# A change to a kernel

A Trainium2 kernel in raw Bass. Each change is traced through the code before it is run; then its result is given, and at the end why.

## The inputs

From the reference program:

~~~python
kernel_name = 'mk_gnn_preln_d1_gnn_r32_bf7e59'
~~~

The reference program's inputs, by name, type and shape:

~~~text
x: float32 [3125, 128]
src: int32 [103125]
dst: int32 [103125]
L0_gnn_Wq: float32 [2, 128, 128]
L0_gnn_bq: float32 [2, 128]
L0_gnn_Wk: float32 [2, 128, 128]
L0_gnn_bk: float32 [2, 128]
L0_gnn_Wv: float32 [2, 128, 128]
L0_gnn_bv: float32 [2, 128]
L0_gnn_Wo: float32 [2, 128, 128]
L0_gnn_bo: float32 [2, 128]
L0_gnn_Wpos: float32 [2, 128, 128]
L0_gnn_bpos: float32 [2, 128]
L0_gnn_Wdeg: float32 [2, 1, 128]
L0_gnn_bdeg: float32 [2, 128]
L0_gnn_ln1_g: float32 [2, 128]
L0_gnn_ln1_b: float32 [2, 128]
L0_gnn_ln2_g: float32 [2, 128]
L0_gnn_ln2_b: float32 [2, 128]
L0_gnn_W1: float32 [2, 128, 512]
L0_gnn_b1: float32 [2, 512]
L0_gnn_W2: float32 [2, 512, 128]
L0_gnn_b2: float32 [2, 128]
~~~

## The kernel

This version passes the check below. Parts that the changes do not touch are left out, as marked.

~~~python
from contextlib import ExitStack
import numpy as np
import concourse.bass as bass
from concourse import mybir
F32 = mybir.dt.float32
BF16 = mybir.dt.bfloat16
I32 = mybir.dt.int32
U32 = mybir.dt.uint32
U8 = mybir.dt.uint8
ALU = mybir.AluOpType
ACT = mybir.ActivationFunctionType
AX = mybir.AxisListType.X
ENG = mybir.EngineType
P = 128
N, D, H, L, FF = 3125, 128, 8, 2, 512
HD = D // H
E = 103125
BLOCKS = -(-N // P)
NP = BLOCKS * P
TAIL = N - (BLOCKS - 1) * P
TILES = -(-E // P)
G = 4
RING = 8
OH = 4
STEPS = TILES - 1 + BLOCKS
GROUPS = -(-STEPS // G)
STEPS_P = GROUPS * G
TILES_P = STEPS_P - (BLOCKS - 1)
SC = -(-STEPS_P // P)
TC = -(-TILES_P // P)
BODY = 4
BODIES = GROUPS // BODY
FC = FF // P
STEP_CONSTS = 8
CONSTS = 22
KV = 2 * D
AGG = D + H
LO = 64
HI = NP // LO
RANKED = BLOCKS - 1
CHUNK_SIZES = (3, 3, 3, 3, 3, 3, 3, 2, 2)
CHUNKS = [(sum(CHUNK_SIZES[:c]), size) for c, size in enumerate(CHUNK_SIZES)]
NCH = len(CHUNKS)
CB = max(CHUNK_SIZES)
def ready(c):
    last = CHUNKS[c][0] + CHUNKS[c][1]
    return GROUPS if last == BLOCKS else -(-(last * (STEPS_P - 2) // RANKED) // G)
READY = [ready(c) for c in range(NCH)]
BASE = [r + 1 for r in READY]
HT = 52
HSTEPS = -(-TILES // HT)
HE = HSTEPS * HT
W_POS, W_QKV, W_O, W_1, W_2 = 0, D, 4 * D, 5 * D, 5 * D + FF
W_COLS = W_2 + FC * D
V_G1, V_B1, V_G2, V_B2, V_POS, V_DEG, V_FF = range(W_COLS, W_COLS + 7)
W_ALL = V_FF + FC
R_QKV, R_O, R_2 = 0, 3 * D, 4 * D
R_ALL = 5 * D
DVE_NORM, DVE_O, DVE_LN2, DVE_Y, DVE_LN1, DVE_POS, DVE_QKV, DVE_SCORES, DVE_Q2, DVE_LOOP, DVE_Q3 = 0, 2, 4, 9, 11, 13, 14, 16, 17, 18, 19
PE_OUT, PE_O, PE_LN2, PE_FF, PE_Y, PE_LN1, PE_POS, PE_QKV = 1, 2, 5, 6, 8, 12, 13, 14
ACT_OUT, ACT_STD2, ACT_LN2, ACT_FF, ACT_STD1, ACT_LN1, ACT_Q1, ACT_LOOP, ACT_Q2 = 1, 3, 5, 6, 10, 12, 16, 17, 18
SP_OUT, SP_TABLE = 10, 16
SLOTS = BASE[-1] + DVE_Q3 + 1
def step_of(n):
    return n // GROUPS, n % GROUPS
def gathers(n):
    return min(G, STEPS - n % GROUPS * G)
def landed(n):
    return 16 * sum(gathers(k) for k in range(n % RING, n + 1, RING))
def blocks_by(c):
    return CHUNKS[c][0] + CHUNKS[c][1]
def turn_numbers():
    turns, used = {}, [0] * 8
    def use(phase, c, what, k):
        turns[phase, c, what] = (k, used[k])
        used[k] += 1
    for c in range(NCH):
        use(0, c, "ln1", 1 + 2 * (c % 2))
        use(0, c, "pos", 4 + c % 2)
        for j in range(CHUNKS[c][1]):
            use(0, c, f"p{j}", 6 + (CHUNKS[c][0] + j) % 2)
    for phase in range(1, L + 1):
        for s in range(SLOTS):
            for c in range(NCH):
                a, b = (4, 6) if c == NCH - 1 else (3, 1) if c == NCH - 2 else (1, 3)
                at = s - BASE[c]
                if at == PE_OUT:
                    use(phase, c, "out", a)
                elif at == PE_O:
                    use(phase, c, "o", b)
                elif at == PE_LN2:
# ... lines 92 to 97 left out
                if phase < L:
# ... lines 99 to 102 left out
                    elif at == PE_QKV:
                        use(phase, c, "p0", a)
                        use(phase, c, "p1", b)
                    elif at == PE_QKV + 1 and CHUNKS[c][1] == 3:
                        use(phase, c, "p2", a)
    return turns
TURN = turn_numbers()
def build(nc, x_in, src_flat, src_tiles, dst_tiles, dst_last, weights, rows, wdeg_in, out):
    with ExitStack() as ctx:
        def sb(name, shape, dt=F32):
            return ctx.enter_context(nc.sbuf_tensor(name, shape, dt))
        def sem(name):
            return ctx.enter_context(nc.semaphore(name))
        bank = [ctx.enter_context(nc.psum_tensor(f"bank{i}", [P, 512], F32)) for i in range(8)]
        kv_table = [nc.dram_tensor(f"kv_table{l}", [NP, KV], F32, kind="Internal").ap() for l in range(L)]
        rel_table = nc.dram_tensor("rel_table", [SC * P, P], BF16, kind="Internal").ap()
# ... lines 119 to 125 left out
        w = [sb(f"w{l}", [P, W_ALL]) for l in range(L)]
        row = [sb(f"row{l}", [P, R_ALL]) for l in range(L)]
        wdeg = sb("wdeg", [1, L, D])
        pos_bias = sb("pos_bias", [P, L])
        x0 = sb("x0", [P, BLOCKS, D])
        x = sb("x", [P, BLOCKS, D])
        xn = sb("xn", [P, 2, CB, D])
        xnT = sb("xnT", [P, 2, CB * P])
        qkv = sb("qkv", [P, 2, CB, 3 * D])
        hT = sb("hT", [P, FC, CB * P])
        qp = sb("qp", [P, BLOCKS, 3, D], BF16)
        qres = sb("qres", [P, 2, CB, D])
        agg = sb("agg", [P, BLOCKS, AGG])
        stats = sb("stats", [P, BLOCKS, 6])
        mv = sb("mv", [P, BLOCKS, 2])
        std = sb("std", [P, BLOCKS])
        rstd = sb("rstd", [P, BLOCKS])
        shift = sb("shift", [P, BLOCKS])
        x_sums = sb("x_sums", [P, 2, BLOCKS])
        loop_prod = sb("loop_prod", [P, CB, D])
        loop_att = sb("loop_att", [P, BLOCKS * H])
        loop_nan = sb("loop_nan", [P, BLOCKS * H], U8)
        rsum = sb("rsum", [P, BLOCKS, H])
        degrow = sb("degrow", [1, NP])
        rel = sb("rel", [P, SC * P])
        srcidx = sb("srcidx", [P, SC * P], U32)
        rankrow = sb("rankrow", [1, SC * P], I32)
        relT = sb("relT", [P, 2, BODY, G * P], BF16)
        apart = sb("apart", [P, G * P], BF16)
        kvr = sb("kvr", [P, RING, G, KV])
        onehot = sb("onehot", [P, OH, G, P])
        onehotT = sb("onehotT", [P, 2, G, P], BF16)
        prod = sb("prod", [P, G, D])
        att = sb("att", [P, 2, G * H])
        attc = sb("attc", [P, 2, G * H])
        attnan = sb("attnan", [P, 2, G * H], U8)
        msg = sb("msg", [P, 2, G, AGG])
        last_i = sb("last_i", [P, TC], I32)
        last_f = sb("last_f", [P, TC])
        thr = sb("thr", [P, BLOCKS - 1])
        below = sb("below", [P, BLOCKS - 1, TC])
        count = sb("count", [P, BLOCKS - 1])
        first = sb("first", [P, BLOCKS + 1])
        number = sb("number", [P, BLOCKS])
        number128 = sb("number128", [P, BLOCKS])
        pinned = sb("pinned", [P, BLOCKS])
        size = sb("size", [P, BLOCKS])
        key = sb("key", [P, BLOCKS])
        smaller = sb("smaller", [P, BLOCKS, BLOCKS])
        sized = sb("sized", [P, BLOCKS, BLOCKS])
        rank = sb("rank", [P, BLOCKS])
        begin = sb("begin", [P, BLOCKS])
        end = sb("end", [P, BLOCKS])
        ahead = sb("ahead", [P, BLOCKS])
        perm = sb("perm", [P, BLOCKS])
        permrow = sb("permrow", [1, BLOCKS], I32)
        stepno = sb("stepno", [P, SC])
        ended = sb("ended", [P, SC, BLOCKS])
        inside = sb("inside", [P, SC, BLOCKS])
        steprank = sb("steprank", [P, SC])
        block128 = sb("block128", [P, SC])
        tile_f = sb("tile_f", [P, SC])
        tileno = sb("tileno", [P, SC], U32)
        rankT = sb("rankT", [SC, P], I32)
        half_of = sb("half_of", [HI, BLOCKS])
        halfno = sb("halfno", [HI, 1])
# ... lines 192 to 199 left out
        degR = sb("degR", [HI, LO])
        src_nat = qkv[:].rearrange("p u b c -> p (u b c)")[:, 0:HE].bitcast(I32)
        spare = agg[:].rearrange("p b c -> p (b c)")
        low_i = spare[:, 0:HE].bitcast(I32)
        high_i = spare[:, HE:2 * HE].bitcast(I32)
        squares = agg[:, :, 0:D]
        spare = qp[:].rearrange("p b k c -> p (b k c)")
        low = spare[:, 0:HE]
        high = spare[:, HE:2 * HE]
        oh_low = spare[:, 2 * HE:2 * HE + 2 * LO * HT].rearrange("p (u n t) -> p u n t", u=2, t=HT)
        spare = kvr[:].rearrange("p r g c -> p (r g c)")
        step_dst, step_src = (spare[:, k * SC * P:(k + 1) * SC * P].bitcast(I32) for k in range(2))
        step_dst_f, step_src_f = (spare[:, k * SC * P:(k + 1) * SC * P] for k in (2, 3))
        xn_all = spare[:, 0:NP].rearrange("p (b c) -> p b c", c=D)
        spare_bf = spare[:, 4 * SC * P:].bitcast(BF16)
        digit = spare_bf[:, 0:LO * HT].rearrange("p (n t) -> p n t", t=HT)
        oh_high = spare_bf[:, LO * HT:(LO + 2 * HI) * HT].rearrange("p (u n t) -> p u n t", u=2, t=HT)
        rel_bf = prod[:].rearrange("p j d -> p (j d)")[:, 0:SC * P // 2].bitcast(BF16)
        s_x = sem("s_x")
        s_last = sem("s_last")
# ... lines 220 to 232 left out
        s_halfperm = sem("s_halfperm")
        s_rows = sem("s_rows")
        s_rows_f = sem("s_rows_f")
        s_rowsT_ps = sem("s_rowsT_ps")
# ... lines 237 to 262 left out
        s_xn_all = sem("s_xn_all")
# ... lines 264 to 268 left out
        s_rsum = sem("s_rsum")
        s_norm = sem("s_norm")
        s_var2 = sem("s_var2")
        s_std2 = sem("s_std2")
        s_rstd2 = sem("s_rstd2")
        s_xn2 = sem("s_xn2")
        s_var1 = sem("s_var1")
        s_std1 = sem("s_std1")
        s_rstd1 = sem("s_rstd1")
        s_xn1 = sem("s_xn1")
        s_q1 = sem("s_q1")
        s_r1 = sem("s_r1")
        s_q2 = sem("s_q2")
        s_q3 = sem("s_q3")
        s_table = [sem(f"s_table{u}") for u in range(2)]
        s_loop_att = sem("s_loop_att")
        s_loop_ex = sem("s_loop_ex")
        s_agg0 = sem("s_agg0")
        s_out = sem("s_out")
        s_rel_bf = sem("s_rel_bf")
        s_rel_table = sem("s_rel_table")
        s_relT = [sem(f"s_relT{u}") for u in range(2)]
        s_apart = sem("s_apart")
        s_kv = [sem(f"s_kv{r}") for r in range(RING)]
        s_oh = sem("s_oh")
        s_ohT = sem("s_ohT")
        s_qe = sem("s_qe")
        s_prod = sem("s_prod")
        s_att = sem("s_att")
        s_clip = sem("s_clip")
        s_attc = sem("s_attc")
        s_ex = sem("s_ex")
        s_den = sem("s_den")
        s_msg = sem("s_msg")
        s_agg_ps = sem("s_agg_ps")
        s_agg = sem("s_agg")
        def blocks_of(t, c):
            b0, nb = CHUNKS[c]
            return t[:, b0:b0 + nb, :]
        def bank_blocks(phase, c, what):
            return bank[TURN[phase, c, what][0]][:, 0:CHUNKS[c][1] * D].rearrange("p (b c) -> p b c", c=D)
        def bank_cols(phase, c, what):
            return bank[TURN[phase, c, what][0]][:, 0:CHUNKS[c][1] * P]
        def full(phase, c, what):
            k, before = TURN[phase, c, what]
            return s_full[k], before + 1
        def read(phase, c, what):
            k, before = TURN[phase, c, what]
            return s_read[k], before + 1
        def buffer(phase, c):
            return (phase * NCH + c) % 2
        def stored(m):
            return 16 * sum(CHUNKS[k % NCH][1] for k in range(m % 2, m + 1, 2))
        def last_p(c):
            return f"p{CHUNKS[c][1] - 1}"
        def agg_bank(n, j):
            return bank[4 + 2 * (n % 2) + j // 2][:, j % 2 * AGG:(j % 2 + 1) * AGG]
        ex = bank[0][:, G * H:2 * G * H]
        iota_ps = bank[0][:, P:2 * P]
        b2_ps = bank[0][:, 2 * P:3 * P]
        bo_ps = bank[0][:, 3 * P:4 * P]
        def read_ranks(engine, n):
            g = n % GROUPS
            return nc.values_load_multi_w_load_instructions(rankrow[0:1, g * G:(g + 1) * G], engines=(engine,), min_val=0, max_val=BLOCKS - 1,
                                                            skip_runtime_bounds_check_because="a count of the blocks whose steps have ended")[1]
        def read_perm(engine, b0, nb, top=BLOCKS - 1):
            return nc.values_load_multi_w_load_instructions(permrow[0:1, b0:b0 + nb], engines=(engine,), min_val=0, max_val=top,
                                                            skip_runtime_bounds_check_because="the number of the block that has a rank")[1]
        program = ctx.enter_context(nc.Block())
        @program.sync
        def _(sp):
            sp.dma_start(last_i[:], dst_last).then_inc(s_last, 16)
            sp.dma_start(src_nat, src_flat).then_inc(s_src, 16)
            for l in range(L):
                sp.dma_start(w[l][:], weights[l]).then_inc(s_w, 16)
                sp.dma_start(row[l][:], rows[l:l + 1, :].broadcast_to([P, R_ALL])).then_inc(s_w, 16)
            sp.dma_start(wdeg[:], wdeg_in).then_inc(s_w, 16)
            sp.wait_ge(s_perm, 1)
            by_block = x_in.rearrange("(b p) c -> p b c", p=P)
            for b0, nb in CHUNKS:
                for j, b in enumerate(read_perm(ENG.SP, b0, nb)):
                    sp.dma_start(x0[:, b0 + j:b0 + j + 1, :], by_block[:, bass.ds(b, 1), :]).then_inc(s_x, 16)
            sp.wait_ge(s_rankT, 1)
            sp.dma_start(rankrow[0:1, :].rearrange("a (c i) -> a c i", i=P), rankT[:].rearrange("c (a i) -> c a i", a=1)).then_inc(s_rankrow, 16)
            sp.wait_ge(s_rel_bf, 1)
            sp.dma_start(rel_table.rearrange("(c p) e -> p c e", p=P), rel_bf.rearrange("p (c e) -> p c e", e=P)).then_inc(s_rel_table, 16)
            sp.wait_ge(s_rel_table, 16)
            def rel_rows(body):
                if body >= 2:
                    sp.wait_ge(s_ohT, (body - 1) * BODY)
                steps = body % BODIES * BODY * G
                sp.dma_start(relT[:, body % 2, :, :].rearrange("p r c -> p (r c)"),
                             rel_table[steps:steps + BODY * G, :].rearrange("(a s) e -> a (s e)", a=1).broadcast_to([P, BODY * G * P])).then_inc(s_relT[body % 2], 16)
            rel_rows(0)
            rel_rows(1)
            sp.wait_ge(s_degR, 1)
            sp.dma_start(degrow[0:1, :].rearrange("a (c i) -> a c i", i=LO), degR[:].rearrange("c (a i) -> c a i", a=1)).then_inc(s_degrow, 16)
            def store_table(l, c):
                b0, nb = CHUNKS[c]
                blocks = read_perm(ENG.SP, b0, nb)
                sp.wait_ge(*read(l, c, last_p(c)))
                table = kv_table[l].rearrange("(b p) c -> p b c", p=P)
                for j, b in enumerate(blocks):
                    sp.dma_start(table[:, bass.ds(b, 1), :], qkv[:, buffer(l, c), j:j + 1, D:3 * D]).then_inc(s_table[buffer(l, c)], 16)
            def store_out(c):
                b0, nb = CHUNKS[c]
                ranks = read_perm(ENG.SP, b0, min(nb, RANKED - b0), RANKED - 1)
                sp.wait_ge(*read(L, c, "y"))
                by_block = out[0:RANKED * P, :].rearrange("(b p) c -> p b c", p=P)
                for j, b in enumerate(ranks):
                    sp.dma_start(by_block[:, bass.ds(b, 1), :], x[:, b0 + j:b0 + j + 1, :]).then_inc(s_out, 16)
                if blocks_by(c) == BLOCKS:
                    sp.dma_start(out[RANKED * P:N, :], x[0:TAIL, RANKED, :]).then_inc(s_out, 16)
            for c in range(NCH):
                store_table(0, c)
            for l in range(L):
                for s in range(SLOTS):
                    if s < GROUPS and s % BODY == 2 and l * BODIES + s // BODY + 2 < L * BODIES:
                        rel_rows(l * BODIES + s // BODY + 2)
                    for c in range(NCH):
                        if l + 1 < L and s - BASE[c] == SP_TABLE:
                            store_table(l + 1, c)
                        if l + 1 == L and s - BASE[c] == SP_OUT:
                            store_out(c)
            sp.wait_ge(s_out, 16 * BLOCKS)
        @program.gpsimd
        def _(pool):
            def iota(t, pattern, base, per_partition=0):
                pool.iota(t, pattern, base=base, channel_multiplier=per_partition, allow_small_or_imprecise_dtypes=True).then_inc(s_const, 1)
            iota(thr[:], [[P, BLOCKS - 1]], P)
            iota(number[:], [[1, BLOCKS]], 0)
            iota(pinned[:, 0:RANKED], [[1, RANKED]], 0)
            iota(stepno[:], [[P, SC]], 0, 1)
            pool.memset(pinned[:, RANKED:BLOCKS], 1e6).then_inc(s_const, 1)
            pool.memset(first[:, 0:1], 0.0).then_inc(s_const, 1)
            pool.memset(first[:, BLOCKS:BLOCKS + 1], float(TILES_P - 1)).then_inc(s_const, 1)
            pool.memset(ones[:], 1.0).then_inc(s_const, 1)
            pool.memset(ident[:], 0.0).then_inc(s_const, 1)
            iota(number128[:], [[P, BLOCKS]], 0)
            iota(digit, [[1, LO], [0, HT]], 0)
            iota(iota_free[:], [[1, P]], 0)
            for t, value in ((valid, 1.0), (half_of, 1.0), (eps, 1e-5), (zeros, 0.0)):
                pool.memset(t[:], value).then_inc(s_const, 1)
            iota(minus_p[:], [[0, 1]], 0, -1)
# ... lines 413 to 419 left out
            pool.wait_ge(s_tileno, 1)
            for rows_of, tiles in ((step_dst, dst_tiles), (step_src, src_tiles)):
                for c in range(SC):
                    pool.indirect_dma_start(rows_of[:, c * P:(c + 1) * P], None, tiles, bass.IndirectOffsetOnAxis(ap=tileno[:, c:c + 1], axis=0)).then_inc(s_rows, 16)
            pool.wait_ge(s_rows, 16 * 2 * SC)
            pool.tensor_copy(step_dst_f, step_dst).then_inc(s_rows_f, 1)
            pool.tensor_copy(step_src_f, step_src).then_inc(s_rows_f, 1)
            pool.wait_ge(s_rows_f, 1)
            pool.wait_ge(s_block128, 1)
            by_step = step_dst_f.rearrange("p (c e) -> p c e", e=P)
            pool.tensor_tensor(by_step, by_step, block128[:].unsqueeze(2).broadcast_to([P, SC, P]), ALU.subtract).then_inc(s_rows_f, 1)
            pool.wait_ge(s_rows_f, 3)
            pool.tensor_copy(rel_bf, step_dst_f).then_inc(s_rel_bf, 1)
            pool.wait_ge(s_w, 16 * (2 * L + 1))
            pool.wait_ge(s_relu, BLOCKS)
            pool.tensor_tensor(x0[:], x0[:], row[L - 1][:, R_2:R_2 + D].unsqueeze(1).broadcast_to([P, BLOCKS, D]), ALU.add).then_inc(s_x0, 1)
            pool.wait_ge(s_xn_all, BLOCKS)
            pool.tensor_tensor(x[:], x[:], row[0][:, R_O:R_O + D].unsqueeze(1).broadcast_to([P, BLOCKS, D]), ALU.add).then_inc(s_bo, 1)
            pool.wait_ge(s_rowsT, 4)
            for n in range(L * GROUPS):
                l, g = step_of(n)
                if g == 0:
                    for u in range(2):
                        pool.wait_ge(s_table[((l + 1) * NCH - 1 - u) % 2], stored((l + 1) * NCH - 1 - u))
                if n >= RING:
                    pool.wait_ge(s_msg, n - RING + 1)
                for j in range(gathers(n)):
                    step = g * G + j
                    pool.indirect_dma_start(kvr[:, n % RING, j, :], None, kv_table[l], bass.IndirectOffsetOnAxis(ap=srcidx[:, step:step + 1], axis=0)).then_inc(s_kv[n % RING], 16)
        @program.tensor
        def _(pe):
# ... lines 451 to 454 left out
            def hist_step(k, buf, start=False, stop=False):
                pe.wait_ge(s_hist_oh, k + 1)
                for t in range(HT):
                    mm = pe.matmul(bank[2][0:LO, 0:HI], oh_low[:, buf, :, t], oh_high[:, buf, :, t], start=start and t == 0, stop=stop and t == HT - 1)
                mm.then_inc(s_hist_mm, 1)
            def turn_rows(which, k):
                rows_f = (step_dst_f, step_src_f)[which]
                for c in range(k * 4, min(SC, (k + 1) * 4)):
                    mm = pe.transpose(bank[4 + 2 * which + k][:, c % 4 * P:(c % 4 + 1) * P], rows_f[:, c * P:(c + 1) * P], ident[:])
                mm.then_inc(s_rowsT_ps, 1)
            for k in range(HSTEPS):
                hist_step(k, k % 2, start=k == 0, stop=k == HSTEPS - 1)
                if k == 3:
                    pe.wait_ge(s_steprank, 1)
                    pe.transpose(bank[1][0:SC, 0:P], steprank[:], ident[:]).then_inc(s_rankT_ps, 1)
                if k == HSTEPS - 6:
                    pe.wait_ge(s_rows_f, 3)
                    for which in range(2):
                        for half in range(2):
                            turn_rows(which, half)
            pe.wait_ge(s_deg, 1)
            pe.transpose(bank[2][0:HI, 0:LO], deg[:], ident[0:LO, 0:LO]).then_inc(s_degT_ps, 1)
# ... lines 477 to 481 left out
            def claim(phase, c, what):
                k, before = TURN[phase, c, what]
                if before:
                    pe.wait_ge(s_read[k], before)
            def turn(phase, c, which):
# ... lines 487 to 490 left out
                elif phase:
                    pe.wait_ge(s_xn1, (phase - 1) * BLOCKS + blocks_by(c))
                else:
                    pe.wait_ge(s_xn_all, blocks_by(c))
                claim(phase, c, which)
                b0, nb = CHUNKS[c]
                for j in range(nb):
                    source = xn[:, buffer(phase, c), j, :] if phase else xn_all[:, b0 + j, :]
                    mm = pe.transpose(bank_cols(phase, c, which)[:, j * P:(j + 1) * P], source, ident[:])
                mm.then_inc(full(phase, c, which)[0], 1)
            def pos(phase, c):
                pe.wait_ge(*read(phase, c, "ln1"))
                claim(phase, c, "pos")
                b0, nb = CHUNKS[c]
                o = bank_cols(phase, c, "pos")
                pe.matmul(o, w[phase][:, W_POS:W_POS + D], xnT[:, buffer(phase, c), 0:nb * P], start=True, stop=False)
                pe.matmul(o, wdeg[0:1, phase, :], degrow[0:1, b0 * P:(b0 + nb) * P], start=False, stop=True).then_inc(full(phase, c, "pos")[0], 1)
            def project(phase, c, j):
                pe.wait_ge(*read(phase, c, "pos"))
                claim(phase, c, f"p{j}")
                k = TURN[phase, c, f"p{j}"][0]
                pe.matmul(bank[k][:, 0:3 * D], xnT[:, buffer(phase, c), j * P:(j + 1) * P], w[phase][:, W_QKV:W_QKV + 3 * D], start=True, stop=True).then_inc(s_full[k], 1)
            def attention_out(phase, c):
                l = phase - 1
                pe.wait_ge(*read(phase, c, "out"))
                claim(phase, c, "o")
                for j in range(CHUNKS[c][1]):
                    mm = pe.matmul(bank_blocks(phase, c, "o")[:, j, :], xnT[:, buffer(phase, c), j * P:(j + 1) * P], w[l][:, W_O:W_O + D], start=True, stop=True)
                mm.then_inc(full(phase, c, "o")[0], 1)
            def hidden(phase, c, f):
                l = phase - 1
                pe.wait_ge(*read(phase, c, "ln2"))
                claim(phase, c, f"f{f}")
                pe.matmul(bank_cols(phase, c, f"f{f}"), w[l][:, W_1 + f * P:W_1 + (f + 1) * P], xnT[:, buffer(phase, c), 0:CHUNKS[c][1] * P], start=True, stop=True).then_inc(full(phase, c, f"f{f}")[0], 1)
            def ff_out(phase, c, blocks, done):
                l = phase - 1
                if 0 in blocks:
                    pe.wait_ge(*read(phase, c, f"f{FC - 2}"))
                    pe.wait_ge(*read(phase, c, f"f{FC - 1}"))
                    claim(phase, c, "y")
                for j in blocks:
                    for f in range(FC):
                        mm = pe.matmul(bank_blocks(phase, c, "y")[:, j, :], hT[:, f, j * P:(j + 1) * P], w[l][:, W_2 + f * D:W_2 + (f + 1) * D], start=f == 0, stop=f == FC - 1)
                if done:
                    mm.then_inc(full(phase, c, "y")[0], 1)
            def dense_parts(phase, s):
                for c in range(NCH):
# ... lines 538 to 550 left out
                    elif at == PE_Y:
                        ff_out(phase, c, range(2), nb == 2)
                    elif at == PE_Y + 1 and nb == 3:
                        ff_out(phase, c, range(2, 3), True)
                    if phase < L:
# ... lines 556 to 559 left out
                        elif at == PE_QKV:
                            project(phase, c, 0)
                            project(phase, c, 1)
                        elif at == PE_QKV + 1 and nb == 3:
                            project(phase, c, 2)
            def edge_q(n):
                ranks = read_ranks(ENG.PE, n)
                pe.wait_ge(s_ohT, n + 1)
                if n:
                    pe.wait_ge(s_prod, n)
                for j in range(G):
                    for part in range(3):
                        mm = pe.matmul(bank[2][:, j * D:(j + 1) * D], onehotT[:, n % 2, j, :],
                                       qp[:, bass.ds(ranks[j], 1), part, :].rearrange("p a c -> p (a c)"), start=part == 0, stop=part == 2)
                mm.then_inc(s_qe, 1)
            def edge_sum(n):
                pe.wait_ge(s_msg, n + 1)
                pe.wait_ge(s_den, n + 1)
                pe.wait_ge(s_oh, n + 1)
                for j in range(G):
                    mm = pe.matmul(agg_bank(n, j), onehot[:, n % OH, j, :], msg[:, n % 2, j, :], start=True, stop=True)
                mm.then_inc(s_agg_ps, 1)
# ... lines 582 to 595 left out
            for l in range(L):
                pe.wait_ge(s_q3, (l + 1) * NCH)
                edge_q(l * GROUPS)
                for s in range(SLOTS):
                    n = l * GROUPS + s
                    if s + 1 < GROUPS:
                        edge_q(n + 1)
                    if 1 <= s <= GROUPS:
                        edge_sum(n - 1)
                    dense_parts(l + 1, s)
        @program.scalar
        def _(act):
            def root_var(s_var, var, source, target, s_done):
                act.wait_ge(s_var, var)
                act.activation(target, source, ACT.Sqrt, bias=eps[:]).then_inc(s_done, 1)
# ... lines 611 to 613 left out
            act.copy(high, high_i).then_inc(s_digits, 1)
            act.wait_ge(s_const, CONSTS)
            act.wait_ge(s_x, 16 * BLOCKS)
            for b in range(BLOCKS):
                act.activation(x[:, b, :], x0[:, b, :], ACT.Identity, accum_out=x_sums[:, 0, b:b + 1]).then_inc(s_sums_in, 1)
            act.wait_ge(s_mean_in, 1)
            for b in range(BLOCKS):
                act.activation(x[:, b, :], x0[:, b, :], ACT.Square, bias=shift[:, b:b + 1], accum_out=x_sums[:, 1, b:b + 1]).then_inc(s_sums_in, 1)
            root_var(s_var_in, 1, mv[:, :, 1], std[:], s_std)
            act.wait_ge(s_shift, 1)
            for b in range(BLOCKS):
                act.activation(x[:, b, :], x0[:, b, :], ACT.Relu, bias=shift[:, b:b + 1], scale=rstd[:, b:b + 1], accum_out=x_sums[:, 0, b:b + 1]).then_inc(s_relu, 1)
            act.wait_ge(s_relu, BLOCKS)
            act.wait_ge(s_digits, 2)
            for b in range(BLOCKS):
                act.activation(squares[:, b, :], x[:, b, :], ACT.Square, accum_out=x_sums[:, 1, b:b + 1]).then_inc(s_squares, 1)
            root_var(s_var0, 1, mv[:, :, 1], std[:], s_std)
            for which, table in enumerate((rel, srcidx)):
                for k in range(2):
                    act.wait_ge(s_rowsT_ps, 2 * which + k + 1)
                    cols = slice(k * 4 * P, min(SC, (k + 1) * 4) * P)
                    act.copy(table[:, cols], bank[4 + 2 * which + k][:, 0:cols.stop - cols.start]).then_inc(s_rowsT, 1)
            act.wait_ge(s_rowsT, 4)
            act.wait_ge(s_rel_bf, 1)
            act.wait_ge(s_shift, 2)
            for b in range(BLOCKS):
                act.activation(xn_all[:, b, :], x[:, b, :], ACT.Identity, bias=shift[:, b:b + 1], scale=rstd[:, b:b + 1]).then_inc(s_xn_all, 1)
            act.wait_ge(s_degsum_ps, 1)
            act.activation(degstd[:], bank[0][:, 0:1], ACT.Sqrt, scale=1.0 / (N - 1)).then_inc(s_degstd, 1)
            def untranspose(phase, c, which):
                act.wait_ge(*full(phase, c, which))
                if phase == 0 and c >= 2:
                    act.wait_ge(*full(0, c - 2, last_p(c - 2)))
                target = xnT[:, buffer(phase, c), 0:CHUNKS[c][1] * P]
                s_done = read(phase, c, which)[0]
                if which == "out":
                    act.copy(target, bank_cols(phase, c, which)).then_inc(s_done, 1)
                elif which == "ln2":
                    wl = w[phase - 1]
                    act.activation(target, bank_cols(phase, c, which), ACT.Identity, bias=wl[:, V_B2:V_B2 + 1], scale=wl[:, V_G2:V_G2 + 1]).then_inc(s_done, 1)
                else:
                    wl = w[phase]
                    act.activation(target, bank_cols(phase, c, which), ACT.Identity, bias=wl[:, V_B1:V_B1 + 1], scale=wl[:, V_G1:V_G1 + 1]).then_inc(s_done, 1)
            def q_first(phase, c):
                act.wait_ge(*read(phase, c, last_p(c)))
                act.copy(blocks_of(qp[:, :, 0, :], c), qkv[:, buffer(phase, c), 0:CHUNKS[c][1], 0:D]).then_inc(s_q1, 1)
            def q_second(phase, c):
                act.wait_ge(s_r1, phase * NCH + c + 1)
                act.copy(blocks_of(qp[:, :, 1, :], c), qres[:, buffer(phase, c), 0:CHUNKS[c][1], :]).then_inc(s_q2, 1)
            def loop_exp(phase, c):
                b0, nb = CHUNKS[c]
                act.wait_ge(s_loop_att, phase * NCH + c + 1)
                act.activation(agg[:, b0:b0 + nb, D:AGG], loop_att[:, b0 * H:(b0 + nb) * H].rearrange("p (b h) -> p b h", h=H), ACT.Exp).then_inc(s_loop_ex, 1)
            def gelu(phase, c, f):
                l, nb = phase - 1, CHUNKS[c][1]
                act.wait_ge(*full(phase, c, f"f{f}"))
                if f == 0 and c:
                    act.wait_ge(*full(phase, c - 1, "y"))
                elif f == 0 and phase > 1:
                    act.wait_ge(*full(phase - 1, NCH - 1, "y"))
                act.activation(hT[:, f, 0:nb * P], bank_cols(phase, c, f"f{f}"), ACT.Gelu, bias=w[l][:, V_FF + f:V_FF + f + 1]).then_inc(read(phase, c, f"f{f}")[0], 1)
# ... lines 675 to 700 left out
            def edge_spread(n):
                r = n % BODY
                if r == 0:
                    act.wait_ge(s_relT[n // BODY % 2], 16 * (n // BODY // 2 + 1))
                if n:
                    act.wait_ge(s_ohT, n)
                act.activation(apart[:], relT[:, n // BODY % 2, r, :], ACT.Abs, bias=minus_p[:]).then_inc(s_apart, 1)
                act.wait_ge(s_apart, n + 1)
                if n >= 2:
                    act.wait_ge(s_qe, n - 1)
                act.activation(onehotT[:, n % 2, :, :].rearrange("p j e -> p (j e)"), apart[:], ACT.Relu, bias=1.0, scale=-1.0).then_inc(s_ohT, 1)
            def edge_exp(n):
                act.wait_ge(s_attc, n + 1)
                act.activation(ex, attc[:, n % 2, :], ACT.Exp).then_inc(s_ex, 1)
                if n >= 2:
                    act.wait_ge(s_agg_ps, n - 1)
                act.activation(msg[:, n % 2, :, D:AGG], attc[:, n % 2, :].rearrange("p (j h) -> p j h", h=H), ACT.Exp).then_inc(s_den, 1)
# ... lines 718 to 728 left out
            for l in range(L):
                for s in range(SLOTS):
                    n = l * GROUPS + s
                    if s < GROUPS:
                        edge_exp(n)
                        if n + 2 < L * GROUPS:
                            edge_spread(n + 2)
                    dense_parts(l + 1, s)
        @program.vector
        def _(dve):
            links = [0]
            def link(instruction):
                links[0] += 1
                instruction.then_inc(s_chain, 1)
                dve.wait_ge(s_chain, links[0])
            def hist_step(k):
                if k >= 2:
                    dve.wait_ge(s_hist_mm, k - 1)
                for oh, values, count_of in ((oh_low, low, LO), (oh_high, high, HI)):
                    ins = dve.tensor_tensor(oh[:, k % 2, :, :], digit[:, 0:count_of, :], values[:, k * HT:(k + 1) * HT].unsqueeze(1).broadcast_to([P, count_of, HT]), ALU.is_equal)
                ins.then_inc(s_hist_oh, 1)
            def scale_and_shift(n):
                dve.wait_ge(s_std, n + 1)
                dve.reciprocal(rstd[:], std[:]).then_inc(s_rstd, 1)
                dve.wait_ge(s_rstd, n + 1)
                dve.scalar_tensor_tensor(out=shift[:], in0=mv[:, :, 0], scalar=-1.0, in1=rstd[:], op0=ALU.mult, op1=ALU.mult).then_inc(s_shift, 1)
            def input_mean():
                dve.wait_ge(s_sums_in, BLOCKS)
                dve.tensor_scalar(shift[:], x_sums[:, 0, :], -1.0 / D, None, ALU.mult).then_inc(s_mean_in, 1)
                dve.tensor_scalar(mv[:, :, 0], x_sums[:, 0, :], 1.0 / D, None, ALU.mult)
            def input_var():
                dve.wait_ge(s_sums_in, 2 * BLOCKS)
                dve.tensor_scalar(mv[:, :, 1], x_sums[:, 1, :], 1.0 / D, None, ALU.mult).then_inc(s_var_in, 1)
            def first_layer_var():
                dve.wait_ge(s_squares, BLOCKS)
                link(dve.tensor_scalar(x_sums[:], x_sums[:], 1.0 / D, None, ALU.mult))
                link(dve.tensor_tensor(shift[:], x_sums[:, 0, :], x_sums[:, 0, :], ALU.mult))
                dve.tensor_copy(mv[:, :, 0], x_sums[:, 0, :])
                dve.tensor_tensor(mv[:, :, 1], x_sums[:, 1, :], shift[:], ALU.subtract).then_inc(s_var0, 1)
            def by_block(t, n, size_of=BLOCKS):
                return t.unsqueeze(1).broadcast_to([P, n, size_of])
            def rank_blocks():
                dve.wait_ge(s_first_ps, 1)
# ... lines 772 to 777 left out
                link(dve.tensor_reduce(begin[:], sized[:], AX, ALU.add))
                link(dve.tensor_tensor(smaller[:], by_block(rank[:], BLOCKS), number[:].unsqueeze(2).broadcast_to([P, BLOCKS, BLOCKS]), ALU.is_equal))
                link(dve.tensor_tensor(smaller[:], smaller[:], by_block(number[:], BLOCKS), ALU.mult))
                link(dve.tensor_reduce(perm[:], smaller[:], AX, ALU.add))
                dve.tensor_copy(permrow[:], perm[0:1, :]).then_inc(s_perm, 1)
            def place_steps():
                link(dve.tensor_tensor(end[:], begin[:], size[:], ALU.add))
                link(dve.tensor_tensor(ahead[:], first[:, 0:BLOCKS], begin[:], ALU.subtract))
                steps = stepno[:].unsqueeze(2).broadcast_to([P, SC, BLOCKS])
                link(dve.tensor_tensor(ended[:], by_block(end[:], SC), steps, ALU.is_le))
                dve.tensor_reduce(steprank[:], ended[:], AX, ALU.add).then_inc(s_steprank, 1)
# ... lines 789 to 793 left out
                link(dve.tensor_tensor(tile_f[:], tile_f[:], stepno[:], ALU.add))
                dve.tensor_scalar(tileno[:], tile_f[:], float(TILES_P - 1), None, ALU.min).then_inc(s_tileno, 1)
                link(dve.tensor_tensor(inside[:], inside[:], by_block(number128[:], SC), ALU.mult))
                dve.tensor_reduce(block128[:], inside[:], AX, ALU.add).then_inc(s_block128, 1)
            def place_degrees():
                link(dve.tensor_tensor(moved[:], rank[0:HI, :], number[0:HI, :], ALU.subtract))
                link(dve.tensor_tensor(moved[:], moved[:], half_of[:], ALU.mult))
                link(dve.tensor_reduce(halfrank[:], moved[:], AX, ALU.add))
                link(dve.scalar_tensor_tensor(out=halfrank[:], in0=halfrank[:], scalar=2.0, in1=halfno[:], op0=ALU.mult, op1=ALU.add))
                dve.tensor_scalar(halfperm[:], iota_free[0:HI, 0:HI], halfrank[:], None, ALU.is_equal).then_inc(s_halfperm, 1)
# ... lines 804 to 814 left out
            for k in range(HSTEPS):
# ... lines 816 to 820 left out
                elif k == 4:
                    dve.wait_ge(s_rankT_ps, 1)
                    dve.tensor_copy(rankT[:], bank[1][0:SC, 0:P]).then_inc(s_rankT, 1)
                elif k == 5:
                    input_mean()
# ... lines 826 to 847 left out
            for l in range(L):
                link(dve.tensor_tensor(pos_bias[:, l:l + 1], w[l][:, V_POS:V_POS + 1], w[l][:, V_DEG:V_DEG + 1], ALU.add))
                link(dve.tensor_scalar(w[l][:, W_QKV:W_QKV + D], w[l][:, W_QKV:W_QKV + D], HD ** -0.5, None, ALU.mult))
                link(dve.tensor_scalar(row[l][:, R_QKV:R_QKV + D], row[l][:, R_QKV:R_QKV + D], HD ** -0.5, None, ALU.mult))
            def by_head(t):
                return t.rearrange("p b (h d) -> p b h d", d=HD)
            stats_done = [0]
            def norm_stats(c, s_var):
                b0, nb = CHUNKS[c]
                for b in range(b0, b0 + nb):
                    dve.bn_stats(stats[:, b, :], x[:, b, :]).then_inc(s_stats, 1)
                stats_done[0] += nb
                dve.wait_ge(s_stats, stats_done[0])
                for b in range(b0, b0 + nb):
                    dve.bn_aggr(mv[:, b, :], stats[:, b, :]).then_inc(s_var, 1)
            def normalise(phase, c, s_root, s_inverse, s_done):
                b0, nb = CHUNKS[c]
                m = (phase - 1) * NCH + c + 1
                dve.wait_ge(s_root, m)
                dve.reciprocal(rstd[:, b0:b0 + nb], std[:, b0:b0 + nb]).then_inc(s_inverse, 1)
                dve.wait_ge(s_inverse, m)
                for j in range(nb):
                    b = b0 + j
                    dve.tensor_scalar(xn[:, buffer(phase, c), j, :], x[:, b, :], mv[:, b, 0:1], rstd[:, b:b + 1], ALU.subtract, ALU.mult).then_inc(s_done, 1)
                dve.wait_ge(s_done, (phase - 1) * BLOCKS + b0 + nb)
            def attention_norm(phase, c):
                b0, nb = CHUNKS[c]
                l, m = phase - 1, (phase - 1) * NCH + c + 1
                dve.wait_ge(s_agg, l * STEPS_P + READY[c] * G)
                dve.reciprocal(rsum[:, b0:b0 + nb, :], agg[:, b0:b0 + nb, D:AGG]).then_inc(s_rsum, 1)
                dve.wait_ge(s_rsum, m)
                dve.tensor_tensor(by_head(xn[:, buffer(phase, c), 0:nb, :]), by_head(blocks_of(agg[:, :, 0:D], c)),
                                  rsum[:, b0:b0 + nb, :].unsqueeze(3).broadcast_to([P, nb, H, HD]), ALU.mult).then_inc(s_norm, 1)
            def add_to_x(phase, c, which):
                dve.wait_ge(*full(phase, c, which))
                dve.tensor_tensor(blocks_of(x, c), blocks_of(x, c), bank_blocks(phase, c, which), ALU.add).then_inc(read(phase, c, which)[0], 1)
                dve.wait_ge(*read(phase, c, which))
            def add_b2(phase, c, n):
                if phase < L:
                    dve.wait_ge(s_ex, n + 1)
                    dve.tensor_tensor(blocks_of(x, c), blocks_of(x, c), b2_ps.unsqueeze(1).broadcast_to([P, CHUNKS[c][1], D]), ALU.add).then_inc(s_b2, 1)
                else:
                    dve.tensor_tensor(blocks_of(x, c), blocks_of(x, c), blocks_of(x0, c), ALU.add).then_inc(s_b2, 1)
                dve.wait_ge(s_b2, (phase - 1) * NCH + c + 1)
            def add_bo(phase, c, n):
                dve.wait_ge(s_ex, n + 1)
                dve.tensor_tensor(blocks_of(x, c), blocks_of(x, c), bo_ps.unsqueeze(1).broadcast_to([P, CHUNKS[c][1], D]), ALU.add).then_inc(s_bo, 1)
                dve.wait_ge(s_bo, 1 + (phase - 1) * NCH + c + 1)
            def position(phase, c):
                dve.wait_ge(*full(phase, c, "pos"))
                cols = xnT[:, buffer(phase, c), 0:CHUNKS[c][1] * P]
                dve.scalar_tensor_tensor(out=cols, in0=bank_cols(phase, c, "pos"), scalar=pos_bias[:, phase:phase + 1], in1=cols, op0=ALU.add, op1=ALU.add).then_inc(read(phase, c, "pos")[0], 1)
            def qkv_bias(phase, c, j):
                k = TURN[phase, c, f"p{j}"][0]
                m = phase * NCH + c
                dve.wait_ge(*full(phase, c, f"p{j}"))
                if j == 0 and m >= 2:
                    dve.wait_ge(s_table[m % 2], stored(m - 2))
                    dve.wait_ge(s_q1, m - 1)
                    dve.wait_ge(s_agg0, m - 1)
                dve.tensor_tensor(qkv[:, buffer(phase, c), j, :], bank[k][:, 0:3 * D], row[phase][:, R_QKV:R_QKV + 3 * D], ALU.add).then_inc(s_read[k], 1)
            def q_rest(phase, c):
                m, nb, u = phase * NCH + c, CHUNKS[c][1], buffer(phase, c)
                dve.wait_ge(s_q1, m + 1)
                if m >= 2:
                    dve.wait_ge(s_q3, m - 1)
                dve.tensor_tensor(qres[:, u, 0:nb, :], qkv[:, u, 0:nb, 0:D], blocks_of(qp[:, :, 0, :], c), ALU.subtract).then_inc(s_r1, 1)
            def q_third(phase, c):
                m, nb, u = phase * NCH + c, CHUNKS[c][1], buffer(phase, c)
                dve.wait_ge(s_q2, m + 1)
                dve.tensor_tensor(blocks_of(qp[:, :, 2, :], c), qres[:, u, 0:nb, :], blocks_of(qp[:, :, 1, :], c), ALU.subtract).then_inc(s_q3, 1)
            def loop_scores(phase, c):
                b0, nb = CHUNKS[c]
                u = buffer(phase, c)
                dve.wait_ge(*read(phase, c, last_p(c)))
                cols = slice(b0 * H, (b0 + nb) * H)
                link(dve.tensor_tensor(loop_prod[:, 0:nb, :], qkv[:, u, 0:nb, 0:D], qkv[:, u, 0:nb, D:2 * D], ALU.mult))
                link(dve.tensor_reduce(loop_att[:, cols], loop_prod[:, 0:nb, :].rearrange("p b (h d) -> p (b h) d", d=HD), AX, ALU.add))
                link(dve.tensor_tensor(loop_nan[:, cols], loop_att[:, cols], loop_att[:, cols], ALU.not_equal))
                link(dve.tensor_scalar(loop_att[:, cols], loop_att[:, cols], -50.0, 50.0, ALU.max, ALU.min))
                dve.copy_predicated(loop_att[:, cols], loop_nan[:, cols], zeros[:, 0:nb * H]).then_inc(s_loop_att, 1)
            def loop_values(phase, c):
                b0, nb = CHUNKS[c]
                dve.wait_ge(s_loop_ex, phase * NCH + c + 1)
                dve.tensor_tensor(by_head(agg[:, b0:b0 + nb, 0:D]), by_head(qkv[:, buffer(phase, c), 0:nb, 2 * D:3 * D]),
                                  agg[:, b0:b0 + nb, D:AGG].unsqueeze(3).broadcast_to([P, nb, H, HD]), ALU.mult).then_inc(s_agg0, 1)
            def dense_parts(phase, s):
                n = (phase - 1) * GROUPS + min(s, GROUPS - 1)
                for c in range(NCH):
                    at, nb = s - BASE[c], CHUNKS[c][1]
# ... lines 938 to 949 left out
                    if phase < L:
                        if at == DVE_LN1:
                            normalise(phase, c, s_std1, s_rstd1, s_xn1)
                            add_bo(phase, c, n)
                        elif at == DVE_POS:
                            position(phase, c)
                        elif at == DVE_QKV:
                            qkv_bias(phase, c, 0)
                            qkv_bias(phase, c, 1)
                        elif at == DVE_QKV + 1 and nb == 3:
                            qkv_bias(phase, c, 2)
                        elif at == DVE_SCORES:
                            loop_scores(phase, c)
                        elif at == DVE_Q2:
                            q_rest(phase, c)
                        elif at == DVE_LOOP:
                            loop_values(phase, c)
                        elif at == DVE_Q3:
                            q_third(phase, c)
            def edge_onehot(n):
                g = n % GROUPS
                if n >= OH:
                    dve.wait_ge(s_agg_ps, n - OH + 1)
                dve.tensor_tensor(onehot[:, n % OH, :, :], iota_ps.unsqueeze(1).broadcast_to([P, G, P]),
                                  rel[:, g * G:(g + 1) * G].unsqueeze(2).broadcast_to([P, G, P]), ALU.is_equal).then_inc(s_oh, 1)
            def edge_prod(n):
                dve.wait_ge(s_kv[n % RING], landed(n))
                dve.wait_ge(s_qe, n + 1)
                dve.tensor_tensor(prod[:], kvr[:, n % RING, :, 0:D], bank[2][:].rearrange("p (j c) -> p j c", c=D), ALU.mult).then_inc(s_prod, 1)
            def edge_att(n):
                dve.wait_ge(s_prod, n + 1)
                dve.tensor_reduce(att[:, n % 2, :], prod[:].rearrange("p j (h d) -> p (j h) d", d=HD), AX, ALU.add).then_inc(s_att, 1)
            def edge_clip(n):
                dve.wait_ge(s_att, n + 1)
                dve.tensor_tensor(attnan[:, n % 2, :], att[:, n % 2, :], att[:, n % 2, :], ALU.not_equal)
                dve.tensor_scalar(attc[:, n % 2, :], att[:, n % 2, :], -50.0, 50.0, ALU.max, ALU.min).then_inc(s_clip, 1)
            def edge_guard(n):
                dve.wait_ge(s_clip, n + 1)
                dve.copy_predicated(attc[:, n % 2, :], attnan[:, n % 2, :], zeros[:, 0:G * H]).then_inc(s_attc, 1)
            def edge_msg(n):
                dve.wait_ge(s_ex, n + 1)
                dve.tensor_tensor(by_head(msg[:, n % 2, :, 0:D]), by_head(kvr[:, n % RING, :, D:KV]),
                                  ex.rearrange("p (j h) -> p j h", h=H).unsqueeze(3).broadcast_to([P, G, H, HD]), ALU.mult).then_inc(s_msg, 1)
            def edge_add(n, j, ranks):
                if j == 0:
                    dve.wait_ge(s_agg_ps, n + 1)
                dve.wait_ge(s_agg, n * G + j)
                target = agg[:, bass.ds(ranks[j], 1), :].rearrange("p a c -> p (a c)")
                dve.tensor_tensor(target, target, agg_bank(n, j), ALU.add).then_inc(s_agg, 1)
            def edge_iteration(n):
                g = n % GROUPS
                ranks = read_ranks(ENG.DVE, n - 2) if g >= 2 else None
                def add(j):
                    if g >= 2:
                        edge_add(n - 2, j, ranks)
# ... lines 1005 to 1012 left out
                add(3)
                if n + 2 < L * GROUPS:
                    edge_onehot(n + 2)
                edge_guard(n)
            for source, target in ((iota_free[:], iota_ps), (row[0][:, R_2:R_2 + D], b2_ps), (row[1][:, R_O:R_O + D], bo_ps)):
                dve.tensor_copy(target, source).then_inc(s_bias_ps, 1)
            dve.wait_ge(s_bias_ps, 3)
# ... lines 1020 to 1036 left out
            for l in range(L):
                dve.wait_ge(s_agg0, (l + 1) * NCH)
                for s in range(SLOTS):
                    n = l * GROUPS + s
                    if s < GROUPS:
                        edge_iteration(n)
                    elif s == GROUPS:
                        edge_msg(n - 1)
                        for k in (n - 2, n - 1):
                            ranks = read_ranks(ENG.DVE, k)
                            for j in range(G):
                                edge_add(k, j, ranks)
                    dense_parts(l + 1, s)
OUT_SHAPE = (N, D)
def kernel(**inputs):
    import concourse.bacc as bacc
    from concourse.bass_utils import run_bass_kernel_spmd
    def get(name):
        return np.asarray(inputs["L0_gnn_" + name])
    x_pad = np.concatenate([np.asarray(inputs["x"]), np.zeros((NP - N, D), np.float32)])
    pad = TILES_P * P - E
    src_tiles = np.concatenate([np.asarray(inputs["src"]), np.full(pad, NP - 1, np.int32)]).reshape(TILES_P, P)
    dst_tiles = np.concatenate([np.asarray(inputs["dst"]), np.full(pad, NP, np.int32)]).reshape(TILES_P, P)
    src_flat = np.concatenate([np.asarray(inputs["src"]), np.full(HE * P - E, NP - 1, np.int32)]).reshape(P, HE)
    dst_last = np.full((TC * P,), NP, np.int32)
    dst_last[:TILES_P] = dst_tiles[:, P - 1]
    dst_last = np.ascontiguousarray(dst_last.reshape(TC, P).T)
# ... lines 1064 to 1074 left out
    args = {k: nc.dram_tensor(k, a.shape, mybir.dt.from_np(a.dtype), kind="ExternalInput").ap() for k, a in arrays.items()}
    out = nc.dram_tensor("out", OUT_SHAPE, F32, kind="ExternalOutput").ap()
    build(nc, out=out, **args)
    result = run_bass_kernel_spmd(nc, [arrays], core_ids=[0])
    return result.results[0]["out"]
~~~

## The check

Each version is built for the chip and then run in the instruction-level simulator with its race detector on. The run must end, and the outputs must be finite and agree with the reference within bounds. A version can fail by a data race, a semaphore race, a deadlock, NaN or inf, wrong values, a read of memory that it has not written, or a refusal by the build. The simulator fills memory that was never written with NaN and refuses most reads of bytes that still belong to an earlier tile.

## Change 1, to the kernel above

~~~diff
--- before.py
+++ after.py
@@ -63,8 +63,17 @@
 SLOTS = BASE[-1] + DVE_Q3 + 1
 def step_of(n):
     return n // GROUPS, n % GROUPS
+ROW_GROUPS = 16
+ROW_STEPS = ROW_GROUPS * G
+ROW_LOADS = 8
+ROW_SEMS = 4
+def by_rows(n):
+    g = n % GROUPS
+    return g % ROW_GROUPS == ROW_GROUPS - 1 and g * G + G <= STEPS
+def row_number(n):
+    return sum(by_rows(k) for k in range(n))
 def gathers(n):
-    return min(G, STEPS - n % GROUPS * G)
+    return G - 1 if by_rows(n) else min(G, STEPS - n % GROUPS * G)
 def landed(n):
     return 16 * sum(gathers(k) for k in range(n % RING, n + 1, RING))
 def blocks_by(c):
@@ -150,6 +159,7 @@
         rel = sb("rel", [P, SC * P])
         srcidx = sb("srcidx", [P, SC * P], U32)
         rankrow = sb("rankrow", [1, SC * P], I32)
+        srcrow = sb("srcrow", [P // ROW_STEPS, SC * P], I32)
         relT = sb("relT", [P, 2, BODY, G * P], BF16)
         apart = sb("apart", [P, G * P], BF16)
         kvr = sb("kvr", [P, RING, G, KV])
@@ -290,6 +300,8 @@
         s_relT = [sem(f"s_relT{u}") for u in range(2)]
         s_apart = sem("s_apart")
         s_kv = [sem(f"s_kv{r}") for r in range(RING)]
+        s_srcrow = sem("s_srcrow")
+        s_by_row = [sem(f"s_by_row{k}") for k in range(ROW_SEMS)]
         s_oh = sem("s_oh")
         s_ohT = sem("s_ohT")
         s_qe = sem("s_qe")
@@ -350,6 +362,8 @@
                     sp.dma_start(x0[:, b0 + j:b0 + j + 1, :], by_block[:, bass.ds(b, 1), :]).then_inc(s_x, 16)
             sp.wait_ge(s_rankT, 1)
             sp.dma_start(rankrow[0:1, :].rearrange("a (c i) -> a c i", i=P), rankT[:].rearrange("c (a i) -> c a i", a=1)).then_inc(s_rankrow, 16)
+            sp.wait_ge(s_rows, 16 * 2 * SC)
+            sp.dma_start(srcrow[:], step_src[ROW_STEPS - 1::ROW_STEPS, :]).then_inc(s_srcrow, 16)
             sp.wait_ge(s_rel_bf, 1)
             sp.dma_start(rel_table.rearrange("(c p) e -> p c e", p=P), rel_bf.rearrange("p (c e) -> p c e", e=P)).then_inc(s_rel_table, 16)
             sp.wait_ge(s_rel_table, 16)
@@ -379,12 +393,30 @@
                     sp.dma_start(by_block[:, bass.ds(b, 1), :], x[:, b0 + j:b0 + j + 1, :]).then_inc(s_out, 16)
                 if blocks_by(c) == BLOCKS:
                     sp.dma_start(out[RANKED * P:N, :], x[0:TAIL, RANKED, :]).then_inc(s_out, 16)
+            def fetch_rows(n, half):
+                l, g = step_of(n)
+                if half == 0:
+                    for u in range(2):
+                        sp.wait_ge(s_table[((l + 1) * NCH - 1 - u) % 2], stored((l + 1) * NCH - 1 - u))
+                    sp.wait_ge(s_msg, n - RING + 1)
+                chunk, row = divmod(g * G + G - 1, P)
+                row //= ROW_STEPS
+                for p0 in range(half * P // 2, (half + 1) * P // 2, ROW_LOADS):
+                    sources = nc.values_load_multi_w_load_instructions(srcrow[row:row + 1, chunk * P + p0:chunk * P + p0 + ROW_LOADS], engines=(ENG.SP,), min_val=0, max_val=NP - 1,
+                                                                       skip_runtime_bounds_check_because="the number of a node")[1]
+                    for i, node in enumerate(sources):
+                        sp.dma_start(kvr[p0 + i:p0 + i + 1, n % RING, G - 1, :], kv_table[l][bass.ds(node, 1), :]).then_inc(s_by_row[row_number(n) % ROW_SEMS], 16)
             for c in range(NCH):
                 store_table(0, c)
+            sp.wait_ge(s_srcrow, 16)
             for l in range(L):
                 for s in range(SLOTS):
                     if s < GROUPS and s % BODY == 2 and l * BODIES + s // BODY + 2 < L * BODIES:
                         rel_rows(l * BODIES + s // BODY + 2)
+                    for half in range(2):
+                        n = l * GROUPS + s + RING - BODY * half
+                        if s + RING - BODY * half < GROUPS and by_rows(n):
+                            fetch_rows(n, half)
                     for c in range(NCH):
                         if l + 1 < L and s - BASE[c] == SP_TABLE:
                             store_table(l + 1, c)
@@ -635,6 +667,7 @@
                     act.copy(table[:, cols], bank[4 + 2 * which + k][:, 0:cols.stop - cols.start]).then_inc(s_rowsT, 1)
             act.wait_ge(s_rowsT, 4)
             act.wait_ge(s_rel_bf, 1)
+            act.wait_ge(s_srcrow, 16)
             act.wait_ge(s_shift, 2)
             for b in range(BLOCKS):
                 act.activation(xn_all[:, b, :], x[:, b, :], ACT.Identity, bias=shift[:, b:b + 1], scale=rstd[:, b:b + 1]).then_inc(s_xn_all, 1)
@@ -974,6 +1007,9 @@
                                   rel[:, g * G:(g + 1) * G].unsqueeze(2).broadcast_to([P, G, P]), ALU.is_equal).then_inc(s_oh, 1)
             def edge_prod(n):
                 dve.wait_ge(s_kv[n % RING], landed(n))
+                if by_rows(n):
+                    k = row_number(n)
+                    dve.wait_ge(s_by_row[k % ROW_SEMS], 16 * P * (k // ROW_SEMS + 1))
                 dve.wait_ge(s_qe, n + 1)
                 dve.tensor_tensor(prod[:], kvr[:, n % RING, :, 0:D], bank[2][:].rearrange("p (j c) -> p j c", c=D), ALU.mult).then_inc(s_prod, 1)
             def edge_att(n):
~~~

### Trace

1. The diff, hunk by hunk.
- Constants and `by_rows`, `row_number`; `gathers(n)` becomes `G - 1` for chosen groups, which moves `landed(n)` and Pool's gather loop.
- New buffer `srcrow` of `[2, 896]` I32; new semaphores `s_srcrow` and four `s_by_row`.
- SP: wait on `s_rows`, then a DMA of two rows of `step_src` into `srcrow`.
- SP: `fetch_rows(n, half)` writes `kvr[p, n % RING, G - 1, :]` a lane at a time; a wait on `s_srcrow`; calls inside the slot loop.
- ACT: wait on `s_srcrow` before the `xn_all` writes.
- DVE: `edge_prod` waits on `s_by_row`.

2. Numbers. TILES = 806, BLOCKS = 25, STEPS = 830, GROUPS = 208, STEPS_P = 832, SC = 7, BODIES = 52, NP = 3200. `by_rows` holds for g = 15, 31, ..., 191; g = 207 fails since 207*4+4 = 832 > 830. That is 12 rows a layer, 24 in all. As 208 % 8 = 0 and g % 8 = 7, every such group lies in ring slot 7.

3. Space. Printed buffers, in bytes per partition: weights and rows 18512, wdeg and pos_bias 1032, x0 and x 25600, xn through qres 43776 (qp 19200 among them), agg 13600, statistics 1300, the loop buffers with rsum 3336, degrow 12800, rel with srcidx and rankrow 10752, relT and apart 9216, kvr 32768, onehots 10240, prod through msg 6976, and the placement tables about 9280. The sum is about 199.2 thousand. `srcrow` adds 3584. Against about 212,992 usable (the Trainium skill gives roughly 208 KiB after the descriptor scratch) some 10,000 remain for the declarations left out, of which the visible uses (`ident`, `iota_free`, `degR`, small vectors) suggest one or two thousand. A refusal for space is not indicated, though the exact total cannot be formed.

4. Does `srcrow` hold the right numbers? `step_src[63::64, :]` picks partitions 63 and 127, shape [2, 896], equal to `srcrow`. Partition p, chunk c of `step_src` is step c*128+p. For g = 15, j = 3: step 63, `divmod` gives (0, 63), row 0. For g = 31: step 127, row 1. For g = 191: step 767 = 5*128+127, row 1, chunk 5. Column `chunk*P + p0 + i` is lane p0+i, as in `srcidx[:, step]`, which is the transposed copy of the same words. The partition stride is in dim 0, where a DMA takes its partitions. Values lie in 0..3199, and `kv_table[l]` has 3200 rows. Right values, in bounds.

5. Is `step_src` complete when copied, and unspoiled? SP waits `s_rows` for 16*2*7 = 224, the total of all fourteen gathers, so no partial count can meet it. `xn_all` takes kvr columns 0..3199 and covers `step_src` (896..1791); ACT now has `act.wait_ge(s_srcrow, 16)` before those writes. Pool's later gathers into low slots need `s_table`, which follows projection of `xn_all`, hence follows that ACT wait. Nothing else is seen writing those columns.

6. Does the new early SP wait close a cycle? SP's next wait was already `s_rel_bf`, which Pool posts after its own `s_rows` wait. Pool reaches the gathers through `s_tileno` from DVE, and SP has no instruction between the two waits that they could need. No cycle is added there.

7. First row fetch, n = 15. Half 0 at SP slot 7 waits both `s_table` totals for layer 0, then `s_msg >= 8`, so `edge_msg(7)`, the last reader of slot 7, has completed. It writes lanes 0..63 of `kvr[:, 7, 3, :]`; half 1 at slot 11 writes 64..127 and inherits the wait by SP program order. Pool writes j = 0..2 only, being different bytes. The earlier j = 3 gather of n = 7 was awaited by `edge_prod(7)` through `landed(7)` = 64.

8. Counts. `landed(15)` = 16*(4+3) = 112, matching Pool's issues. Each row gives 128 DMAs of 16, that is 2048, on its own semaphore k % 4. `edge_prod` waits for 2048*(k//4+1): 2048 for k = 0, 4096 for k = 4, 12288 for k = 23. Could row k+4 supply increments to row k's wait? Row k+4 comes at least 64 groups later, and its fetch waits on `s_msg` far beyond row k's `edge_prod`; so only the row's own completions meet the wait. DMAs finish out of order, but only the full count passes.

9. Reads. `edge_prod(15)` waits before reading slot 7; `edge_msg(15)` follows on DVE after `s_ex`, which itself depends on that product. At n = 23 Pool rewrites j = 3 only after `s_msg >= 16`. For n = 207, `gathers` is 2 and j = 2, 3 keep finite data of n = 199, an ordinary group.

10. Can SP stall the chain? At slot 16m+7 it waits for `edge_msg(16m+7)`. Rel rows are issued before that: at slot 16m+6 body 4m+3, covering groups to 16m+15. Spreads, queries and products for groups up to 16m+9 thus have data. Between slots 16m+7 and 16m+11, `rel_rows` at 16m+10 waits `s_ohT >= 16m+12`, i.e. `edge_spread(16m+11)`, at ACT slot 16m+9; this precedes any need of row 16m+15. `store_table` at BASE+16 waits for biases of DVE slots BASE+14 and BASE+15, also earlier than `edge_prod(16m+15)`.

11. Does a delayed store block DVE? `qkv_bias` of chunk c waits for the store of c-2. READY for chunks 6 and 8 is 182 and 208, so that store belongs to SP slot 199 and the bias to DVE slot 223: 24 slots of slack against an SP delay of about one. Layer 1 stores are all issued inside the layer 0 loop, before the layer 1 fetch at slot 7 waits for them.

12. Repeated `s_table` waits in layer 0 (slots 23, 39, 55, ...) overlap layer 1 increments from slot 43. Could those meet the wait falsely? The same SP queue already met the identical threshold at slot 7, before any such store, so the later waits prove nothing new.

13. Legality. `row` in `fetch_rows` is local and hides the weights list only there. Loads of eight values and a load from partition 1 are new shapes of a used call; the Trainium skill does not say of a limit there. Source and target are both `[1, 256]` F32 with no cast, legal on SP. `s_by_row` tops out at 12288. Left-out lines (`edge_iteration`, `dense_parts`) are not guessed at.

14. Weighing. No unordered access, miscounted wait or cycle was found. The riskiest access is the SP write to slot 7, j = 3, closed by `sp.wait_ge(s_msg, n - RING + 1)` and by DVE's `s_by_row` wait; the `step_src` copy is closed by ACT's `s_srcrow` wait. What stays open is builder behaviour over the register loads. A pass is forecast.

Verdict before the run: it passes the check (chance of passing: 82 in 100).

### Result

The version passed the check. It also gave the right result on a Trainium2 chip.

## Why change 1 passed

A near version failed with a data race:

~~~text
RaceCondition: Single-core race (core 0)
WRITE(kvr) without proper synchronization with prior op READ(kvr) that updates s_srcrow to 16, but this WRITE only waited on s_srcrow >= 0. The prior op is SDMA packets on HWDGE queue of SP (qSPDynamicHW) engines 0,1 (#33 on engine 0).
Prior Instruction I-247 :  SP DMACopy wait:S[s_rows]>=224 out=[dt.int32@srcrow_set:[[896, 2], [1, 896]]] in=[dt.int32@kvr_set+516992:[[524288, 2], [1, 896]]] queue=qSPDynamicHW mode=Copy oob_is_err=True cce_op=AluOpType.bypass single_packet=False ant_dge_precooked=False  update:S[s_srcrow]+=16
[cut]
~~~

From that version to this one:

~~~diff
--- before.py
+++ after.py
@@ -668,4 +668,5 @@
             act.wait_ge(s_rowsT, 4)
             act.wait_ge(s_rel_bf, 1)
+            act.wait_ge(s_srcrow, 16)
             act.wait_ge(s_shift, 2)
             for b in range(BLOCKS):
~~~

The weak place is the new copy `sp.dma_start(srcrow[:], step_src[ROW_STEPS - 1::ROW_STEPS, :])`. Its source aliases kvr columns 896 to 1791, and `xn_all` takes columns 0 to 3199 of the same buffer. ACT's activations for blocks 7 to 13 therefore overwrite words that the copy may still be reading.

`act.wait_ge(s_rel_bf, 1)` shows only that Pool has finished its conversion; it says nothing of SP's DMA. `act.wait_ge(s_srcrow, 16)` closes this. Pool's later gathers into slots 0 and 1 follow through `xn_all`, the projections and `s_table`.

The near version differs only by that line. Its message names I-247 as the prior READ: offset 516992 is 63*8192 + 896 and the step 524288 is 64*8192, so partitions 63 and 127, the words of `step_src`. The WRITE "only waited on s_srcrow >= 0". The writer is cut off; it is likely ACT's `xn_all` activation.

The rule, from the Trainium skill's DMA and architecture pages and agreeing with the message: engines synchronise only through semaphores, and a DMA is known to have finished only at its full increment of 16. SP's own `sp.wait_ge(s_srcrow, 16)` does not hold ACT back.

The trace in hindsight. The forecast was right. Step 5 decided it: it found that `xn_all` covers `step_src` and named ACT's new wait as the line that closes it, which is the pair that the near version's message bears on.

Two slips. In step 13, `row` "hides the weights list". It hides the list of bias rows; the weights are in `w`. In step 3, `degR` is counted among the declarations left out, but its declaration is printed: 64 F32 words, 256 bytes per partition, missing from the sum. Nothing rests on either.

The recounted values hold: 224, 112, 2048, 12288, chunk 6's store at slot 199 and chunk 8's bias at 223. The pass settles the open doubts of steps 3 and 13: the space fits, and the builder takes loads of eight values and from partition 1. Step 3 guessed at undisplayed declarations.

To carry over. When a change adds a DMA that reads a buffer later reused under another name, check that the engine writing the new name waits on that DMA's own completion semaphore, or follows such a wait through other engines' semaphores. A wait on another engine's read of the same bytes does not cover it, unless that engine had itself waited for the DMA.
